# A change to a kernel

A Trainium2 kernel in raw Bass. Each change is traced through the code before it is run; then its result is given, and at the end why.

## The inputs

The reference program's inputs, by name, type and shape:

~~~text
x: float32 [8, 512, 2048]
ctx_4096: float32 [8, 512, 2048]
L0_ffn_W: float32 [2048, 2048]
L0_ffn_bias: float32 [2048]
L0_ffn_A: float32 [16, 16, 2048]
L0_ffn_Bf: float32 [16, 2048, 16]
L0_ffn_coeffs: float32 [16]
L0_ffn_scales: float32 [16]
~~~

## The kernel

This version passes the check below. Parts that the changes do not touch are left out, as marked.

~~~python
from contextlib import ExitStack
import numpy as np
import concourse.bass as bass
from concourse import mybir
F32 = mybir.dt.float32
F16 = mybir.dt.float16
I32 = mybir.dt.int32
ALU = mybir.AluOpType
ACT = mybir.ActivationFunctionType
AX = mybir.AxisListType
T = 128
BATCH, L, D = 8, 512, 2048
TB = L // T
WC = 512
CH = 256
CHUNKS = D // CH
N = BATCH * CHUNKS
SUB = CH // T
XB, VB, LB = 3, 2, 5
LAG, KQ, WR = 14, 4, 3
UNFOLD_FROM = 8
PW, PREPARED = 4, 8
TOPK = int(2 * np.log(L))
KEPT2 = TOPK - 8
NEG = -3.0e38
EPS = 1e-5
ROWS = BATCH * L
TILES = ROWS // T
OT = D // T
DB = D // T
EXPERTS, RANK = 16, 16
ER = EXPERTS * RANK // T
W_SCALE = 2.0 ** 14
H_SCALE = 2.0 ** 10
LAG_SCALE = 2.0 ** 12
EXP_BITS = 0x7F800000
INV_BITS = 0x7F000000
ROOT_BITS = 0x5F3759DF
LINKS, TILE_LINKS, ROOT_LINKS = 12, 9, 14
def position_order():
    p = np.arange(T)
    return np.concatenate([p, 2 * T - 1 - p, 2 * T + p, L - 1 - p])
def lag_order():
    n = np.arange(1, T)
    return np.concatenate([[T], n, [0], 2 * T - n])
# ... lines 46 to 77 left out
def lags_of(weights):
    return weights.rearrange("p (h a l) -> p h a l", h=2, a=2)
def at_least(engine, sem, value):
    if isinstance(value, int) and value <= 0:
        return
    engine.wait_ge(sem, value)
def wait_apart(nc, engine, sem, value, cell):
    at_least(engine, sem, value)
    nc.vector.memset(cell, 0.0)
# ... lines 87 to 120 left out
class Shared:
    def __init__(self, nc, ctx, x, values, consts):
        sb = lambda name, shape, dt=F32: ctx.enter_context(nc.sbuf_tensor(name, shape, dt))
        sem = lambda name: ctx.enter_context(nc.semaphore(name))
# ... lines 125 to 139 left out
    def load_x(self, sp, n):
        sp.dma_start(self.xs[n % XB][:, :, :], chunk_of(self.x, n)).then_inc(self.x_in[n % XB], 16)
    def load_v(self, sp, n):
        sp.dma_start(self.vs[n % VB][:, :, :], chunk_of(self.values, n)).then_inc(self.v_in[n % VB], 16)
        sp.dma_start(self.last[n % LB][:, :], last_row_of(self.values, n).partition_broadcast(T)
                     ).then_inc(self.last_in[n % LB], 16)
    def load_fold(self, sp):
        sp.dma_start(self.fold[:], self.consts["fold"]).then_inc(self.const_in[0], 16)
    def load_matrices(self, sp):
        for name, dst in (("inv", self.inv), ("lags", self.lags), ("ident16", self.ident16), ("out", self.outm)):
            sp.dma_start(dst[:], self.consts[name]).then_inc(self.const_in[1], 16)
def columns_of(n):
    return slice((n % CHUNKS) * CH, (n % CHUNKS + 1) * CH)
def chunk_of(dram, n):
    return dram[n // CHUNKS, :, columns_of(n)].rearrange("(k p) d -> p k d", p=T)
def parts_of(dram, n):
    return dram[n // CHUNKS, :, :, columns_of(n)].rearrange("k p d -> p k d")
def last_row_of(dram, n):
    return dram[n // CHUNKS, 3 * T, columns_of(n)]
def flow(nc, shared, x, W, A, Bf, coeffs, scales, parts, x1s, hrow, bias, whi, wlo, wscale, out):
# ... lines 160 to 162 left out
    part_rows = parts.rearrange("b k p d -> (b k p) d")
    windows = CHUNKS * (BATCH - 1) + LAG + CHUNKS
    with ExitStack() as ctx:
        sb = lambda name, shape, dt=F32: ctx.enter_context(nc.sbuf_tensor(name, shape, dt))
        sem = lambda name: ctx.enter_context(nc.semaphore(name))
# ... lines 168 to 175 left out
        with ExitStack() as early:
            pre = lambda name, shape, dt=F32: early.enter_context(nc.sbuf_tensor(name, shape, dt))
# ... lines 178 to 185 left out
        attn = sb("f_attn", [T, D])
# ... lines 187 to 200 left out
        rows = [sb(f"a_rows{i}", [T, D]) for i in range(2)]
# ... lines 202 to 236 left out
        ps = ctx.enter_context(nc.psum_tensor("a_ps", [T, 4, 2, CH], F32))
        f_ps = ctx.enter_context(nc.psum_tensor("f_ps", [T, TB, WC], F32))
# ... lines 239 to 290 left out
        f_raised = sem("a_f_raised")
        parts_out = sem("a_parts_out")
        rows_in = [sem(f"a_rows_in{i}") for i in range(2)]
        rows_summed = sem("a_rows_summed")
# ... lines 295 to 306 left out
        b_weighted = sem("p_b_weighted")
        delta_mm = sem("p_delta_mm")
        pw_added = sem("p_w_added")
        pw_link = sem("p_link")
        pw_scale_known = sem("p_w_scale_known")
        pw_scaled = sem("p_w_scaled")
        p_hi_done = sem("p_hi_done")
        p_lo_done = sem("p_lo_done")
        pw_summed = sem("p_w_summed")
        p_hi_turned = sem("p_hi_turned")
        p_lo_turned = sem("p_lo_turned")
        p_hi_out = sem("p_hi_out")
        p_lo_out = sem("p_lo_out")
        scale_out = sem("p_scale_out")
        x_bn_done = sem("p_bn_done")
        x_mv_done = sem("p_mv_done")
        x_var_done = sem("p_var_done")
        x_link = sem("p_x_link")
        w_in = [sem(f"f_w_in{i}") for i in range(WR)]
        w_read = sem("f_w_read")
        h_in = [sem(f"f_h_in{i}") for i in range(4)]
        h_out = sem("f_h_out")
        x1_out = sem("f_x1_out")
        attn_in = sem("f_attn_in")
        row_added = sem("f_row_added")
        bn_done = sem("f_bn_done")
        mv_done = sem("f_mv_done")
        f_var_done = sem("f_var_done")
        f_link = sem("f_link")
        f_gain_done = sem("f_gain_done")
        f_shift_done = sem("f_shift_done")
        h_done = sem("f_h_done")
        hi_done = sem("f_hi_done")
        hi_copied = sem("f_hi_copied")
        lo_done = sem("f_lo_done")
        product_mm = sem("f_product_mm")
        y_done = sem("f_y_done")
        y_added = sem("f_y_added")
        x1p_in = sem("f_x1p_in")
        scale_in = sem("f_scale_in")
        bias_in = sem("f_bias_in")
        bias_added = sem("f_bias_added")
        out_out = sem("f_out_out")
        block = ctx.enter_context(nc.Block())
        def stats_tile(w):
            if 1 <= w <= 4:
                return w - 1
            if w >= 5 and (w - 5) % CHUNKS < 4 and (w - 5) // CHUNKS < BATCH - 2:
                return TB * ((w - 5) // CHUNKS + 1) + (w - 5) % CHUNKS
            return None
        def rows_job(w):
            return sum(stats_tile(i) is not None or row_tile(i) is not None for i in range(w % 2, w + 1, 2))
        def row_tile(w):
            if w >= 9 and (w - 9) % CHUNKS < 4 and (w - 9) // CHUNKS < BATCH:
                return TB * ((w - 9) // CHUNKS) + (w - 9) % CHUNKS
            return None
        def product_window(w):
            b, i = divmod(w - LAG, CHUNKS)
            return (b, i) if 0 <= b < BATCH else None
        def folded_once(n):
            return UNFOLD_FROM <= n < LAG
        def turned_by_dma(n):
            at = product_window(n)
            return n < N and at is not None
        def halved_odd(n):
            return turned_by_dma(n)
        def odd_joins(n):
            return SUB * sum(halved_odd(i) for i in range(n))
        def dma_turns(n):
            return sum(turned_by_dma(i) for i in range(n))
        def finished_group(w):
            at = product_window(w - 1)
            return 4 * at[0] + at[1] // 2 if at and at[1] % 2 else None
        @block.sync
        def _(sp):
            def load_x(n):
                if n < N:
                    at_least(sp, q_mm, 2 * (n - XB + 1))
                    shared.load_x(sp, n)
            def load_v(n):
                if n >= N:
                    return
                at_least(sp, v_mm, 2 * (n - VB + 1))
                at_least(sp, z_added, n - LB + 1)
                shared.load_v(sp, n)
            def load_rows(w):
                m, r = stats_tile(w), row_tile(w)
                if m is None and r is None:
                    return
                at_least(sp, rows_done, sum(stats_tile(i) is not None for i in range(w - 1)))
                at_least(sp, lo_done, sum(row_tile(i) is not None for i in range(w - 1)))
                at_least(sp, pw_summed, 2 * min(w - 2, PREPARED))
                source = r if m is None else m + TB
                sp.dma_start(rows[w % 2][:, :], x_rows[source * T:(source + 1) * T, :]).then_inc(rows_in[w % 2], 16)
            def load_attn(r, early):
                if r >= TILES:
                    return
                at_least(sp, row_added, r)
                if r == 0 and early:
                    sp.wait_ge(delta_mm, TB * OT)
                cols = slice(0, D) if r % TB else slice(0, D - CH) if early else slice(D - CH, D)
                sp.wait_ge(parts_out, 16 * (CHUNKS * (r // TB + 1) - (r % TB == 0 and early)))
                sp.dma_start(attn[:, cols], part_rows[r * T:(r + 1) * T, cols]).then_inc(attn_in, 16)
            def store_parts(n):
                sp.wait_ge(out_moved, n + 1)
                sp.dma_start(parts_of(parts, n), so[:, :, :]).then_inc(parts_out, 16)
            def turn_weights(n):
                at_least(sp, w0_mm, 2 * n)
                for part, written in enumerate((scaled, w_low)):
                    sp.wait_ge(written, SUB * (n + 1))
                    sp.dma_start_transpose(w_lag[:, part, :, :], w_row[:, part, :, :].rearrange("p g l -> p (g l)")
                                           ).then_inc(w_dma, 16)
            def store_x1(w, r):
                sp.wait_ge(row_added, r + 1)
                sp.dma_start(x1s[r * T:(r + 1) * T, :], rows[w % 2][:, :]).then_inc(x1_out, 16)
            def store_h(r):
                sp.wait_ge(hi_done, r + 1)
                sp.dma_start(hrow[0, r * T:(r + 1) * T, :], row_hi[:, :]).then_inc(h_out, 16)
                sp.wait_ge(lo_done, r + 1)
                sp.dma_start(hrow[1, r * T:(r + 1) * T, :], row_lo[:, :]).then_inc(h_out, 16)
            def unit_read(u):
                g, q = u // 4, u % 4
                if u < 0:
                    return
                if q == 3:
                    sp.wait_ge(product_mm, TB * (g + 1))
                else:
                    sp.wait_ge(w_read, 3 * g + q + 1)
            def load_weights(u):
                if u >= 16 * BATCH:
                    return
                unit_read(u - WR)
                o, q = u % 16 // 4, u % 4
                for dst, source in ((w_hi, whi), (w_lo, wlo)):
                    sp.dma_start(dst[u % WR][:, :, :, :].rearrange("p a k o -> p (a k o)"),
                                 source[:, o, q].rearrange("p a k o -> p (a k o)")).then_inc(w_in[u % WR], 16)
            def load_h(b, q):
                if b >= BATCH:
                    return
                unit_read(16 * (b - 1) + 12 + q)
                sp.wait_ge(h_out, 32 * TB * (b + 1))
                cols = slice(q * KQ * T, (q + 1) * KQ * T)
                for dst, part in ((h_hi, 0), (h_lo, 1)):
                    sp.dma_start_transpose(dst[q][:, :, :], hrow[part, b * L:(b + 1) * L, cols]).then_inc(h_in[q], 16)
            def load_group(g):
                if g >= 4 * BATCH:
                    return
                b, cols = g // 4, slice(g % 4 * WC, (g % 4 + 1) * WC)
                at_least(sp, y_done, TB * g)
                sp.dma_start(scale_sb[:, :], wscale[cols].partition_broadcast(T)).then_inc(scale_in, 16)
                at_least(sp, bias_added, g)
                sp.dma_start(bias_sb[:, :], bias[cols].partition_broadcast(T)).then_inc(bias_in, 16)
                at_least(sp, out_out, 16 * g)
                sp.wait_ge(x1_out, 16 * TB * (b + 1))
                sp.dma_start(x1p[:, :, :], x1s[b * L:(b + 1) * L, cols].rearrange("(i p) d -> p i d", p=T)
                             ).then_inc(x1p_in, 16)
            def store_group(g):
                b, cols = g // 4, slice(g % 4 * WC, (g % 4 + 1) * WC)
                if g == 4 * BATCH - 1:
                    for t in range(TB):
                        sp.wait_ge(y_added, TB * g + t + 1)
                        sp.dma_start(out[b, t * T:(t + 1) * T, cols], x1p[:, t, :]).then_inc(out_out, 16)
                    return
                sp.wait_ge(y_added, TB * (g + 1))
                sp.dma_start(out[b, :, cols].rearrange("(i p) d -> p i d", p=T), x1p[:, :, :]).then_inc(out_out, 16)
            def load_tile(n):
                if n >= OT:
                    return
                if n < 2:
                    sp.wait_ge(x_bn_done, TB)
                elif n < PW:
                    sp.wait_ge(b_packed, 2 * ER)
                else:
                    sp.wait_ge(p_lo_done, n - PW + 1)
                sp.dma_start(w_sb[:, n % PW, :], W[n * T:(n + 1) * T, :]).then_inc(pw_in[n % PW], 16)
            def turn_high(n):
                sp.wait_ge(p_hi_done, n + 1)
                at_least(sp, p_hi_out, 16 * (n - 1))
                sp.dma_start_transpose(p_hi_t[n % 2][:, :, :], p_hi[n % 2][:, :]).then_inc(p_hi_turned, 16)
            def turn_low(n):
                sp.wait_ge(p_lo_done, n + 1)
                at_least(sp, p_lo_out, 16 * n)
                sp.dma_start_transpose(p_lo_t[:, :, :], p_lo[n % 2][:, :]).then_inc(p_lo_turned, 16)
            def tile_of(dram, n):
                return dram[:, n // TB, :, n % TB].rearrange("p q k o -> p q (k o)")
            def store_high(n):
                sp.wait_ge(p_hi_turned, 16 * (n + 1))
                sp.dma_start(tile_of(whi, n), p_hi_t[n % 2][:, :, :].rearrange("p (q k) o -> p q (k o)", k=KQ)
                             ).then_inc(p_hi_out, 16)
            def store_low(n):
                sp.wait_ge(p_lo_turned, 16 * (n + 1))
                sp.dma_start(tile_of(wlo, n), p_lo_t[:, :, :].rearrange("p (q k) o -> p q (k o)", k=KQ)
                             ).then_inc(p_lo_out, 16)
            def load_first_rows(k, dst):
                sp.dma_start(dst, x_rows[k * T:(k + 1) * T, :]).then_inc(px_in[k], 16)
            load_first_rows(0, rows[0][:, :])
            load_first_rows(1, rows[1][:, :])
            load_first_rows(2, w_sb[:, 0, :])
            load_first_rows(3, w_sb[:, 1, :])
# ... lines 506 to 511 left out
            shared.load_x(sp, 1)
            sp.dma_start(b_in_sb, Bf.rearrange("e (p i) r -> p e (i r)", i=OT)).then_inc(b_in, 16)
            per = EXPERTS // ER
            for h in range(ER):
                for vec, dst in ((coeffs, mix), (scales, mix2)):
                    part = vec[h * per:(h + 1) * per].unsqueeze(1).broadcast_to([per, RANK])
                    sp.dma_start(dst[:, h:h + 1], part.unsqueeze(2)).then_inc(mix_in, 16)
            load_x(2)
            sp.dma_start(a_sb[:, :, :], A.rearrange("(h e) r d -> (e r) h d", h=ER)).then_inc(a_in, 16)
            for n in range(2):
                load_tile(n)
            load_rows(1)
            load_v(2)
            for n in range(2, PW):
                load_tile(n)
            for w in range(windows + 1):
                r, g, at = row_tile(w), finished_group(w), product_window(w)
                made = 1 < w <= PREPARED + 1
                unit = 2 * (w - LAG)
                if 0 < w <= PREPARED:
                    load_rows(w + 1)
                load_x(w + 3)
                if r is not None and r % TB == 0:
                    load_attn(r, False)
                if made:
                    turn_high(2 * w - 4)
                if at:
                    load_weights(unit + 2)
                if at and at[1] == 0 and at[0] > 0:
                    for q in range(2, 4):
                        load_h(at[0], q)
                if g is not None:
                    store_group(g)
                    load_group(g + 1)
                if row_tile(w - 1) is not None:
                    store_h(row_tile(w - 1))
                if w > PREPARED:
                    load_rows(w + 1)
                if at and at[1] == 7:
                    for q in range(2):
                        load_h(at[0] + 1, q)
                if r is not None:
                    store_x1(w, r)
                    if r % TB < TB - 1:
                        load_attn(r + 1, True)
                if made:
                    store_high(2 * w - 4)
                    turn_low(2 * w - 4)
                    load_tile(2 * w - 4 + PW)
                    turn_high(2 * w - 3)
                    store_low(2 * w - 4)
                if w == LAG - 1:
                    sp.wait_ge(p_hi_out, 16 * OT)
                    sp.wait_ge(p_lo_out, 16 * OT)
                    sp.wait_ge(scale_out, 16 * OT)
                    load_weights(0)
                    load_weights(1)
                    load_group(0)
                if turned_by_dma(w):
                    turn_weights(w)
                if at:
                    load_weights(unit + 3)
                load_v(w + 3)
                if w == LAG - 1:
                    for q in range(4):
                        load_h(0, q)
                if made:
                    store_high(2 * w - 3)
                if 1 < w <= PREPARED:
                    turn_low(2 * w - 3)
                    load_tile(2 * w - 3 + PW)
                    store_low(2 * w - 3)
                if w == PREPARED + 2:
                    turn_low(OT - 1)
                    store_low(OT - 1)
                if PREPARED + 1 <= w < PREPARED + 1 + TB:
                    for n in range(TB * (w - PREPARED - 1), TB * (w - PREPARED)):
                        sp.dma_start(wscale[n * T:(n + 1) * T].unsqueeze(1), down[:, n:n + 1]).then_inc(scale_out, 16)
                if 1 <= w <= N:
                    store_parts(w - 1)
                if w >= CHUNKS and w % CHUNKS == 0 and w // CHUNKS <= BATCH:
                    load_attn(TB * (w // CHUNKS - 1), True)
            sp.wait_ge(out_out, 16 * (4 * BATCH - 1 + TB))
        @block.tensor
        def _(pe):
            def fold_matmul(pair, j, k, source):
                return nc.tensor.matmul(ps[:, pair, j, :], fold[:, k, :], source, start=True, stop=True)
            def fold_two(pair, j, terms):
                for i, (k, source) in enumerate(terms):
                    mm = nc.tensor.matmul(ps[:, pair, j, :], fold[:, k, :], source, start=(i == 0), stop=(i == 1))
                return mm
            def values(n):
                pe.wait_ge(v_folded, n + 1)
                at_least(pe, w0_used, 2 * (n - 1))
                if folded_once(n):
                    fold_two(2, 0, ((0, tv[:, 0, :]), (0, tv[:, 1, :])))
                    fold_two(2, 1, ((2, tv[:, 2, :]), (4, tv[:, 3, :]))).then_inc(v_mm, 1)
                    fold_two(3, 0, ((1, tv[:, 2, :]), (1, tv[:, 3, :])))
                    fold_two(3, 1, ((3, tv[:, 0, :]), (5, tv[:, 1, :]))).then_inc(v_mm, 1)
                    return
# ... lines 612 to 616 left out
            def upper(n):
                pe.wait_ge(v_moved, n + 1)
                fold_matmul(2, 0, 0, tv[:, 1, :])
                fold_matmul(2, 1, 2, tv[:, 3, :]).then_inc(u_mm, 1)
                pe.wait_ge(v_patched, n + 1)
                fold_matmul(3, 0, 1, tv[:, 3, :])
                fold_matmul(3, 1, 3, tv[:, 1, :]).then_inc(u_mm, 1)
            def queries(n):
                pe.wait_ge(q_folded, n + 1)
                q = xs[n % XB]
                if n < 2:
                    pe.wait_ge(u_moved, n + 1)
                else:
                    pe.wait_ge(out_moved, n - 1)
                fold_matmul(2, 0, 0, q[:, 0, :])
# ... lines 632 to 636 left out
            def lags(pair, h, mm_done):
                sums, differences = 2 * h, 2 * h + 1
                for k in range(2):
                    for cls in range(2):
                        main = sums if cls == k else differences
                        out = ps[:, pair + k, cls, :]
                        extra = cls == 0
                        for constant, part in ((0, 0), (0, 1), (1, 0)):
                            mm = nc.tensor.matmul(out, lag_mat[:, constant, 2 * cls + k, :], w_lag[:, part, main::TB, :],
                                                  start=(constant + part == 0), stop=(constant == 1 and not extra))
                        if extra:
                            other = differences if k == 0 else sums
# ... lines 649 to 652 left out
            def turn_weights(n):
                for part, written in enumerate((scaled, w_low)):
                    turned = ps[:, part, :, :].rearrange("p j c -> p (j c)").bitcast(F16)
                    pe.wait_ge(w_low, SUB * (n + 1))
                    pe.wait_ge(written, SUB * (n + 1))
                    for i in range(SUB * TB):
                        mm = nc.tensor.transpose(turned[:, i * T:(i + 1) * T],
                                                 w_row[:, part, i // TB, i % TB * T:(i % TB + 1) * T],
                                                 shared.ident16[:, :])
                    mm.then_inc(w_turned, 1)
            def upper_lags(n):
                if turned_by_dma(n):
                    pe.wait_ge(w_dma, 32 * dma_turns(n + 1))
                else:
                    pe.wait_ge(w_moved, 2 * (n + 1 - dma_turns(n + 1)))
                lags(0, 1, w1_mm)
            def lower_lags(n):
                if n + 1 < N:
                    pe.wait_ge(q_used, 2 * (n + 2))
                else:
                    pe.wait_ge(out_moved, n)
                lags(2, 0, w0_mm)
# ... lines 675 to 690 left out
            def output(n):
                if n + 2 < N:
                    pe.wait_ge(u_moved, n + 3)
                    pe.wait_ge(u_patched, n + 3)
                else:
                    pe.wait_ge(w0_used, 2 * (n + 1))
                pe.wait_ge(z_added, n + 1)
                for j, z in enumerate((zu, zf)):
                    for i, (k0, s0, k1, s1) in enumerate(((0, 0, 3, 3), (2, 1, 1, 2))):
                        nc.tensor.matmul(ps[:, 2 + j, i, :], outm[:, k0, :], z[:, s0, :], start=True, stop=False)
                        mm = nc.tensor.matmul(ps[:, 2 + j, i, :], outm[:, k1, :], z[:, s1, :], start=False, stop=True)
                    mm.then_inc(out_mm, 1)
# ... lines 703 to 727 left out
            def turn_b(h):
                at_least(pe, b_weighted, h)
                turned_b = f_ps[:, :, :].rearrange("p a (i o) -> p (a i) o", o=T)
                for i in range(OT):
                    if i % 8 == 0:
                        pe.wait_ge(b_packed, 2 * h + i // 8 + 1)
                    packed = b_sb[2 * h + i // 8].rearrange("p a (i o) -> p (a i) o", o=T)
                    mm = nc.tensor.transpose(turned_b[:, i, :], packed[:, i % 8, :], ident)
                mm.then_inc(b_turned, 1)
            def delta(n, j):
                at_least(pe, pw_added, TB * (n - 1) + j + 1)
                for h in range(ER):
                    mm = nc.tensor.matmul(f_ps[:, j, :], bt_sb[:, h, n * T:(n + 1) * T],
                                          a_sb[:, h, j * WC:(j + 1) * WC], start=(h == 0), stop=(h == ER - 1))
                mm.then_inc(delta_mm, 1)
            def fill(w, at, i):
                if i < 3 and 1 <= w <= PREPARED:
                    delta(2 * w - 2, i + 1)
                if 3 <= i < 7 and 1 <= w <= PREPARED:
                    delta(2 * w - 1, i - 3)
                if i == 7 and w < PREPARED:
                    delta(2 * w, 0)
                product(at, i)
# ... lines 751 to 791 left out
        def _(act):
            def copy(out, source, **how):
                return nc.scalar.activation(out, source, ACT.Copy, **how)
            def normalise(n):
                if n >= N:
                    return
                act.wait_ge(shared.x_in[n % XB], 16 * (n // XB + 1))
                at_least(act, stat_done, n // CHUNKS)
                gain = stat[:, n // CHUNKS % 2]
                for k in range(TB):
                    op = nc.scalar.activation(xs[n % XB][:, k, :], xs[n % XB][:, k, :], ACT.Identity,
                                              bias=gain[:, 1, k:k + 1], scale=gain[:, 0, k:k + 1])
                op.then_inc(q_normed, 1)
            def double_last(n):
                if n >= N:
                    return
                act.wait_ge(shared.last_in[n % LB], 16 * (n // LB + 1))
                at_least(act, v_lowered, n)
                copy(twice[:, :], last[n % LB][:, :], scale=2.0).then_inc(doubled, 1)
            def raise_upper(n):
                act.wait_ge(w1_used, 2 * (n + 1))
                copy(tu[0:1, 0, :], last[n % LB][0:1, :], scale=L * LAG_SCALE).then_inc(u_raised, 1)
            def raise_lower(n):
                act.wait_ge(w0_used, 2 * (n + 1))
                copy(tf[0:1, 0, :], last[n % LB][0:1, :], scale=L * LAG_SCALE).then_inc(f_raised, 1)
# ... lines 817 to 829 left out
            def move_spectrum(n, dst, mm, moved, patched):
                act.wait_ge(mm, 2 * n + 1)
                copy(dst[:, 4:6, :], ps[:, 2, :, :])
                copy(dst[:, 0:2, :], ps[:, 2, :, :]).then_inc(moved, 1)
                act.wait_ge(mm, 2 * n + 2)
                copy(dst[:, 2, :], ps[:, 3, 0, :], scale=rows_but_0[:, 0:1])
                copy(dst[:, 3, :], ps[:, 3, 1, :])
                act.wait_ge(moved, n + 1)
                copy(dst[0:1, 4, :], ps[0:1, 3, 0, :]).then_inc(patched, 1)
            def move_values(n):
                at_least(act, w0_used, 2 * (n - 1))
                move_spectrum(n, vk[n % 2], v_mm, v_moved, v_patched)
            def move_upper(n):
                move_spectrum(n, uk[n % 2], u_mm, u_moved, u_patched)
            def move_lags(n):
                at_least(act, w0_mm, 2 * n)
                for part in range(2):
                    act.wait_ge(w_turned, 2 * (n - dma_turns(n)) + part + 1)
                    copy(w_lag[:, part, :, :].rearrange("p i c -> p (i c)"),
                         ps[:, part, :, :].rearrange("p j c -> p (j c)").bitcast(F16)).then_inc(w_moved, 1)
            def part_corr(n):
                at_least(act, out_moved, n - 1)
                for g in range(SUB):
                    act.wait_ge(corr_mm, SUB * n + g + 1)
                    if halved_odd(n):
                        copy(side[:, g, T:2 * T], corr[:, g, 3 * T:4 * T])
                        copy(side[:, g, 0:1], corr[:, g, 2 * T:2 * T + 1]).then_inc(odd_moved, 1)
                    else:
                        copy(side[:, g, :], corr[:, g, 2 * T:4 * T]).then_inc(odd_moved, 1)
            def exponents(n):
                at_least(act, kept, SUB * n)
                for g in range(SUB):
                    act.wait_ge(max_negated, SUB * n + g + 1)
                    act.wait_ge(corr_mm, SUB * (n + 1))
                    nc.scalar.activation(wts[:, g, :], corr[:, g, :], ACT.Exp, bias=minus_max[:, g:g + 1]
                                         ).then_inc(exp_done, 1)
            def copy_far(n):
                for g in range(SUB):
                    act.wait_ge(kept, SUB * n + g + 1)
                    copy(side[:, g, :].rearrange("p (h l) -> p h l", h=2), lags_of(corr[:, g, :])[:, :, 1, :]
                         ).then_inc(far_copied, 1)
            def scale(n):
                at_least(act, w_turned, 2 * (n - dma_turns(n)))
                at_least(act, w_dma, 32 * dma_turns(n))
                for g in range(SUB):
                    act.wait_ge(share_known, SUB * n + g + 1)
                    act.wait_ge(lags_folded, SUB * n + g + 1)
                    copy(w_row[:, 0, g, :], corr[:, g, :], scale=share[:, g:g + 1]).then_inc(scaled, 1)
            def copy_output(n):
                act.wait_ge(out_mm, 2 * (n + 1))
                at_least(act, out_moved, n)
                act.wait_ge(lags_folded, SUB * min(n + 2, N))
                copy(skew[:, :, :], ps[:, 2:4, 1, :]).then_inc(out_copied, 1)
            def row_normalise(w, r):
                act.wait_ge(f_shift_done, r + 1)
                act.wait_ge(x1_out, 16 * (r + 1))
                nc.scalar.activation(rows[w % 2][:, :], rows[w % 2][:, :], ACT.Identity, bias=f_shift[:, 0:1],
                                     scale=f_gain[:, 0:1]).then_inc(h_done, 1)
            def row_high(w, r):
                act.wait_ge(h_done, r + 1)
                at_least(act, h_out, 32 * r)
                copy(row_hi[:, :], rows[w % 2][:, :]).then_inc(hi_done, 1)
                if r < TB:
                    act.wait_ge(hi_done, r + 1)
                    at_least(act, lo_done, r)
                    copy(f_ps[:, :, :].rearrange("p a c -> p (a c)"), row_hi[:, :]).then_inc(hi_copied, 1)
            def tile_sums(w, n):
                act.wait_ge(pw_added, TB * (n + 1))
                at_least(act, pw_scale_known, n - 1)
                act.wait_ge(rows_done, w)
                at_least(act, pw_summed, n)
                nc.scalar.activation(rows[w % 2][:, :], w_sb[:, n % PW, :], ACT.Abs, accum_out=sums_w[n % 2][:, :]
                                     ).then_inc(pw_summed, 1)
            def tile_scaled(n):
                q = n % PW
                act.wait_ge(pw_scale_known, n + 1)
                copy(w_sb[:, q, :], w_sb[:, q, :], scale=up[n % 2][:, 0:1]).then_inc(pw_scaled, 1)
            def tile_high(n):
                act.wait_ge(pw_scaled, n + 1)
                at_least(act, p_hi_turned, 16 * (n - 1))
                at_least(act, p_lo_done, n - 1)
                copy(p_hi[n % 2][:, :], w_sb[:, n % PW, :]).then_inc(p_hi_done, 1)
# ... lines 912 to 964 left out
        def _(pool):
            def pairs(t):
                return t.rearrange("p (a j) c -> p j a c", j=2)
            def add(whole, part, op):
                return nc.gpsimd.tensor_tensor(whole, whole, part, op)
            def fold_values(n):
                if n >= N:
                    return
                v = vs[n % VB]
                pool.wait_ge(shared.v_in[n % VB], 16 * (n // VB + 1))
                at_least(pool, u_mm, 2 * n)
                by_half = pairs(v[:, :, :])
                nc.gpsimd.tensor_tensor(tv[:, 0:2, :], by_half[:, 0], by_half[:, 1], ALU.add).then_inc(v_paired, 1)
                pool.wait_ge(v_paired, n + 1)
                pool.wait_ge(doubled, n + 1)
                add(tv[:, 0:2, :], twice[:, :].unsqueeze(1).broadcast_to([T, 2, CH]), ALU.subtract
                    ).then_inc(v_lowered, 1)
                pool.wait_ge(v_lowered, n + 1)
                halved = nc.gpsimd.tensor_tensor(tv[:, 2:4, :], by_half[:, 0], by_half[:, 1], ALU.subtract)
                if folded_once(n):
                    halved.then_inc(v_folded, 1)
                    return
                halved.then_inc(v_halved, 1)
                pool.wait_ge(v_halved, n + 1 - sum(folded_once(i) for i in range(n)))
                by_half = pairs(tv[:, :, :])
                nc.gpsimd.tensor_tensor(v[:, 0:2, :], by_half[:, 0], by_half[:, 1], ALU.add)
                nc.gpsimd.tensor_tensor(v[:, 2:4, :], by_half[:, 0], by_half[:, 1], ALU.subtract
                                        ).then_inc(v_folded, 1)
            def fold_queries(n):
                if n >= N:
                    return
                q = xs[n % XB]
                pool.wait_ge(q_normed, n + 1)
                at_least(pool, q_folded, n)
                nc.gpsimd.tensor_tensor(tq[:, 0:2, :], q[:, 0:2, :], q[:, 2:4, :], ALU.add)
                nc.gpsimd.tensor_tensor(tq[:, 2:4, :], q[:, 0:2, :], q[:, 2:4, :], ALU.subtract
                                        ).then_inc(q_halved, 1)
                pool.wait_ge(q_halved, n + 1)
                by_half = pairs(tq[:, :, :])
                nc.gpsimd.tensor_tensor(q[:, 0:2, :], by_half[:, 0], by_half[:, 1], ALU.add)
                nc.gpsimd.tensor_tensor(q[:, 2:4, :], by_half[:, 0], by_half[:, 1], ALU.subtract
                                        ).then_inc(q_folded, 1)
            def add_products(n):
                pool.wait_ge(q_used, 2 * (n + 1))
                add(prod[:, 0:2, :], term[:, 0:2, :], ALU.add).then_inc(prod_added, 1)
                nc.gpsimd.tensor_tensor(prod[:, 2:4, :], term[:, 2:4, :], prod[:, 2:4, :], ALU.subtract
                                        ).then_inc(prod_added, 1)
            def add_upper(n):
                pool.wait_ge(w1_used, 2 * (n + 1))
                add(zu[:, 2:4, :], tu[:, 2:4, :], ALU.subtract)
                pool.wait_ge(u_raised, n + 1)
                add(zu[:, 0:2, :], tu[:, 0:2, :], ALU.add).then_inc(zu_added, 1)
            def add_lower(n):
                pool.wait_ge(w0_used, 2 * (n + 1))
                add(zv[:, 0:2, :], tw[:, 0:2, :], ALU.add)
                add(zv[:, 2:4, :], tw[:, 2:4, :], ALU.subtract).then_inc(z_paired, 1)
                add(zf[:, 2:4, :], tf[:, 2:4, :], ALU.subtract)
                pool.wait_ge(f_raised, n + 1)
                add(zf[:, 0:2, :], tf[:, 0:2, :], ALU.add)
                pool.wait_ge(z_paired, n + 1)
                pool.wait_ge(zu_added, n + 1)
                add(zu[:, 0:2, :], zv[:, 0:2, :], ALU.add)
                add(zu[:, 2:4, :], zv[:, 2:4, :], ALU.add).then_inc(z_added, 1)
            def add_row(w, r):
                pool.wait_ge(rows_in[w % 2], 16 * rows_job(w))
                pool.wait_ge(attn_in, 16 * (r + r // TB + 2))
                add(rows[w % 2][:, :], attn[:, :], ALU.add).then_inc(row_added, 1)
            def add_bias(g):
                pool.wait_ge(x1p_in, 16 * (g + 1))
                pool.wait_ge(bias_in, 16 * (g + 1))
                add(x1p[:, :, :], bias_sb[:, :].unsqueeze(1).broadcast_to([T, TB, WC]), ALU.add
                    ).then_inc(bias_added, 1)
            def add_group(g):
                pool.wait_ge(bias_added, g + 1)
                for t in range(TB):
                    pool.wait_ge(y_done, TB * g + t + 1)
                    add(x1p[:, t, :], y[:, t, :], ALU.add).then_inc(y_added, 1)
            nc.gpsimd.memset(rows_but_0[:, :], 1.0).then_inc(mask_set, 1)
            pool.wait_ge(mask_set, 1)
            nc.gpsimd.memset(rows_but_0[0:1, :], 0.0).then_inc(mask_set, 1)
            def tile_low(n):
                pool.wait_ge(p_hi_done, n + 1)
                at_least(pool, p_lo_turned, 16 * (n - 1))
                nc.gpsimd.tensor_tensor(p_lo[n % 2][:, :], w_sb[:, n % PW, :], p_hi[n % 2][:, :], ALU.subtract
                                        ).then_inc(p_lo_done, 1)
            fold_values(0)
# ... lines 1051 to 1054 left out
            for w in range(windows + 1):
                r, g, at = row_tile(w), finished_group(w), product_window(w)
                if 0 < w < N:
                    add_products(w)
                if g is not None:
                    add_group(g)
                if 1 <= w <= N:
                    add_upper(w - 1)
                if 1 <= w <= N:
                    add_lower(w - 1)
                if r is not None:
                    add_row(w, r)
                if w == PREPARED + 2:
                    tile_low(OT - 1)
                if 1 < w <= PREPARED + 1:
                    tile_low(2 * w - 4)
                fold_queries(w + 2)
                fold_values(w + 2)
                if 1 < w <= PREPARED:
                    tile_low(2 * w - 3)
                if at and at[1] % 2 == 1:
                    add_bias(4 * at[0] + at[1] // 2)
        @block.vector
        def _(dve):
            def product(out, a, b):
                return nc.vector.tensor_tensor(out, a, b, ALU.mult)
            def twice_over(spectrum):
                return spectrum.rearrange("p j c -> p (j c)").unsqueeze(1).broadcast_to([T, 2, 2 * CH])
            def paired(blocks):
                return blocks.rearrange("p (a j) c -> p a (j c)", a=2)
            def four_over(spectrum):
                return spectrum.rearrange("p j c -> p (j c)").unsqueeze(1).unsqueeze(1).broadcast_to([T, 2, 2, 2 * CH])
            def both(blocks):
                return blocks.rearrange("p b (a j) c -> p b a (j c)", a=2)
            def multiply_queries(n):
                v = vk[n % 2]
                dve.wait_ge(v_patched, n + 1)
                at_least(dve, corr_mm, SUB * n)
                at_least(dve, kept, SUB * n)
                at_least(dve, z_added, n - 1)
                dve.wait_ge(q_mm, 2 * n + 1)
                product(paired(prod[:, :, :]), twice_over(ps[:, 2, :, :]), paired(v[:, 0:4, :])).then_inc(q_used, 1)
                dve.wait_ge(q_mm, 2 * n + 2)
                product(paired(term), twice_over(ps[:, 3, :, :]), paired(v[:, 2:6, :])).then_inc(q_used, 1)
            def multiply_upper(n):
                u = uk[n % 2]
                at_least(dve, out_mm, 2 * n)
                dve.wait_ge(w1_mm, 2 * n + 1)
                dve.wait_ge(u_patched, n + 1)
                product(paired(zu[:, :, :]), twice_over(ps[:, 0, :, :]), paired(u[:, 0:4, :])).then_inc(w1_used, 1)
                dve.wait_ge(w1_mm, 2 * n + 2)
                product(paired(tu[:, :, :]), twice_over(ps[:, 1, :, :]), paired(u[:, 2:6, :])).then_inc(w1_used, 1)
            def multiply_lower(n):
                at_least(dve, z_added, n)
                dve.wait_ge(w0_mm, 2 * n + 1)
                product(both(zvf[:, :, :, :]), four_over(ps[:, 2, :, :]), both(vu[n % 2][:, :, 0:4, :])
                        ).then_inc(w0_used, 1)
                dve.wait_ge(w0_mm, 2 * n + 2)
                dve.wait_ge(prod_added, 2 * min(n + 2, N))
                product(both(twf[:, :, :, :]), four_over(ps[:, 3, :, :]), both(vu[n % 2][:, :, 2:6, :])
                        ).then_inc(w0_used, 1)
            def part_corr(n):
                for g in range(SUB):
                    dve.wait_ge(odd_moved, SUB * n + g + 1)
                    if halved_odd(n):
                        sines, near, far = corr[:, g, 2 * T + 1:3 * T], side[:, g, 1:T], side[:, g, T + 1:2 * T]
                        nc.vector.tensor_tensor(near, sines, far, ALU.subtract)
                        nc.vector.tensor_tensor(far, sines, far, ALU.add).then_inc(odd_joined, 1)
                        dve.wait_ge(odd_joined, odd_joins(n) + g + 1)
                    even, odd = corr[:, g, 0:2 * T], corr[:, g, 2 * T:4 * T]
                    nc.vector.tensor_tensor(odd, even, side[:, g, :], ALU.subtract)
                    nc.vector.tensor_tensor(even, even, side[:, g, :], ALU.add).then_inc(corr_folded, 1)
            def largest(n):
                for g in range(SUB):
                    wait_apart(nc, dve, corr_folded, SUB * n + g + 1, idle[:, 7 * g:7 * g + 1])
                    nc.vector.max(top_a[:, g, :], corr[:, g, :]).then_inc(top_a_found, 1)
                for g in range(SUB):
                    dve.wait_ge(top_a_found, SUB * n + g + 1)
                    nc.vector.tensor_scalar(minus_max[:, g:g + 1], top_a[:, g, 0:1], -1.0, None, ALU.mult
                                            ).then_inc(max_negated, 1)
# ... lines 1135 to 1164 left out
            def weights_low(n):
                for g in range(SUB):
                    dve.wait_ge(scaled, SUB * n + g + 1)
                    dve.wait_ge(lags_folded, SUB * n + g + 1)
                    nc.vector.scalar_tensor_tensor(out=w_row[:, 1, g, :], in0=corr[:, g, :], scalar=share[:, g:g + 1],
                                                   in1=w_row[:, 0, g, :], op0=ALU.mult, op1=ALU.subtract
                                                   ).then_inc(w_low, 1)
            def close_statistics(w):
                m = stats_tile(w - 1)
                if m is None or m % TB < TB - 1:
                    return
                of = m // TB + 1
                gain, columns = stat[:, of % 2, :, :], slice((m - TB + 1) % (2 * TB), m % (2 * TB) + 1)
                dve.wait_ge(rows_done, m + 1)
                dve.wait_ge(q_normed, CHUNKS * (of - 1))
                link, base = root_link, ROOT_LINKS * (of - 1)
                nc.vector.scalar_tensor_tensor(out=s_veps[:, :], in0=squares[:, columns], scalar=1.0 / D, in1=eps4[:, :],
# ... lines 1182 to 1185 left out
                for i in range(3):
# ... lines 1187 to 1190 left out
                    nc.vector.tensor_tensor(s_sq[:, :], s_sq[:, :], s_root[:, :], ALU.mult).then_inc(link, 1)
                    dve.wait_ge(link, at + 4)
                    nc.vector.scalar_tensor_tensor(out=s_sq[:, :], in0=s_sq[:, :], scalar=-0.5, in1=three_halves[:, :],
                                                   op0=ALU.mult, op1=ALU.add).then_inc(link, 1)
                    dve.wait_ge(link, at + 5)
                    nc.vector.tensor_tensor(gain[:, 0, :] if i == 2 else s_root[:, :], s_root[:, :], s_sq[:, :], ALU.mult
                                            ).then_inc(link, 1)
                dve.wait_ge(link, base + ROOT_LINKS)
                nc.vector.tensor_tensor(gain[:, 1, :], minus_mean[:, columns], gain[:, 0, :], ALU.mult
                                        ).then_inc(stat_done, 1)
            def part_output(n):
                dve.wait_ge(out_copied, n + 1)
                at_least(dve, parts_out, 16 * n)
                by_sign = so[:, :, :].rearrange("p (j s) c -> p s j c", s=2)
                even, odd = ps[:, 2:4, 0, :], skew[:, :, :]
                nc.vector.tensor_tensor(by_sign[:, 0], even, odd, ALU.add)
                nc.vector.tensor_tensor(by_sign[:, 1], even, odd, ALU.subtract).then_inc(out_moved, 1)
            def row_statistics(w, r):
                dve.wait_ge(row_added, r + 1)
                for j in range(4):
                    op = nc.vector.bn_stats(f_bn[:, j, :], rows[w % 2][:, j * WC:(j + 1) * WC])
                op.then_inc(bn_done, 1)
                wait_apart(nc, dve, bn_done, r + 1, idle[:, 6:7])
                nc.vector.bn_aggr(f_mv[:, :], f_bn[:, :, :].rearrange("p a s -> p (a s)")).then_inc(mv_done, 1)
                dve.wait_ge(mv_done, r + 1)
                nc.vector.tensor_scalar(f_veps[:, :], f_mv[:, 1:2], EPS, None, ALU.add).then_inc(f_var_done, 1)
            def row_gain(r):
                dve.wait_ge(f_var_done, r + 1)
                inverse_root_of_tile(nc, dve, f_veps[:, :], f_root[:, :], f_sq[:, :], f_gain[:, :], H_SCALE, f_link,
                                     TILE_LINKS * r).then_inc(f_gain_done, 1)
                dve.wait_ge(f_gain_done, r + 1)
                nc.vector.tensor_scalar(f_shift[:, :], f_mv[:, 0:1], f_gain[:, 0:1], -1.0, ALU.mult, ALU.mult
                                        ).then_inc(f_shift_done, 1)
            def row_low(w, r):
                dve.wait_ge(hi_done, r + 1)
                at_least(dve, h_out, 32 * r)
                high = row_hi[:, :]
                if r < TB:
                    dve.wait_ge(hi_copied, r + 1)
                    high = f_ps[:, :, :].rearrange("p a c -> p (a c)")
                nc.vector.tensor_tensor(row_lo[:, :], rows[w % 2][:, :], high, ALU.subtract).then_inc(lo_done, 1)
            def scale_group(g):
                dve.wait_ge(scale_in, 16 * (g + 1))
                for t in range(TB):
                    dve.wait_ge(product_mm, TB * g + t + 1)
                    at_least(dve, y_added, TB * (g - 1) + t + 1)
                    product(y[:, t, :], f_ps[:, t, :], scale_sb[:, :]).then_inc(y_done, 1)
            def first_statistics(k, source):
                dve.wait_ge(px_in[k], 16)
                for j in range(4):
                    op = nc.vector.bn_stats(x_bn[k][:, j, :], source[:, j * WC:(j + 1) * WC])
                op.then_inc(x_bn_done, 1)
# ... lines 1243 to 1256 left out
            def weigh(h):
                dve.wait_ge(b_turned, h + 1)
                by_row = bt_sb[:, h, :].rearrange("e (p i) -> e i p", i=OT)
                nc.vector.tensor_scalar(by_row, f_ps[:, :, :].rearrange("p a (i o) -> p (a i) o", o=T), mix[:, h:h + 1],
                                        None, ALU.mult).then_inc(b_weighted, 1)
            def tile_add(n, j):
                if j == 0:
                    dve.wait_ge(pw_in[n % PW], 16 * (n // PW + 1))
                dve.wait_ge(delta_mm, TB * n + j + 1)
                part = w_sb[:, n % PW, j * WC:(j + 1) * WC]
                nc.vector.tensor_tensor(part, part, f_ps[:, j, :], ALU.add).then_inc(pw_added, 1)
# ... lines 1268 to 1335 left out
def program(nc, x, values, W, bias, A, Bf, coeffs, scales, consts, out):
    parts = nc.dram_tensor("parts_scratch", [BATCH, 4, T, D], F32, kind="Internal").ap()
    x1s = nc.dram_tensor("x1_scratch", [ROWS, D], F32, kind="Internal").ap()
    hrow = nc.dram_tensor("h_scratch", [2, ROWS, D], F16, kind="Internal").ap()
    whi = nc.dram_tensor("whi_scratch", [T, D // WC, DB // KQ, TB, KQ, T], F16, kind="Internal").ap()
    wlo = nc.dram_tensor("wlo_scratch", [T, D // WC, DB // KQ, TB, KQ, T], F16, kind="Internal").ap()
    wscale = nc.dram_tensor("wscale_scratch", [D], F32, kind="Internal").ap()
    with ExitStack() as ctx:
        shared = Shared(nc, ctx, x, values, consts)
        flow(nc, shared, x, W, A, Bf, coeffs, scales, parts, x1s, hrow, bias, whi, wlo, wscale, out)
_INS = ["x", "ctx_4096", "L0_ffn_W", "L0_ffn_bias", "L0_ffn_A", "L0_ffn_Bf", "L0_ffn_coeffs", "L0_ffn_scales"]
def kernel(**inputs):
# ... lines 1348 to 1351 left out
    for name in _INS:
# ... lines 1353 to 1357 left out
        args.append(nc.dram_tensor(f"in_{name}_dram", a.shape, mybir.dt.from_np(a.dtype), kind="ExternalInput").ap())
    for name, a in transform_matrices().items():
        a = np.ascontiguousarray(a if a.dtype == np.float16 else a.astype(np.float32))
        arrays[f"const_{name}_dram"] = a
        consts[name] = nc.dram_tensor(f"const_{name}_dram", a.shape, mybir.dt.from_np(a.dtype), kind="ExternalInput").ap()
    out = nc.dram_tensor("out_0_dram", (BATCH, L, D), F32, kind="ExternalOutput").ap()
# ... lines 1364 to 1367 left out
~~~

## The check

Each version is built for the chip and then run in the instruction-level simulator with its race detector on. The run must end, and the outputs must be finite and agree with the reference within bounds. A version can fail by a data race, a semaphore race, a deadlock, NaN or inf, wrong values, a read of memory that it has not written, or a refusal by the build. The simulator fills memory that was never written with NaN and refuses most reads of bytes that still belong to an earlier tile.

## Change 1, to the kernel above

~~~diff
--- before.py
+++ after.py
@@ -327,8 +327,7 @@
         h_in = [sem(f"f_h_in{i}") for i in range(4)]
         h_out = sem("f_h_out")
         x1_out = sem("f_x1_out")
-        attn_in = sem("f_attn_in")
-        row_added = sem("f_row_added")
+        row_added = [sem(f"f_row_added{i}") for i in range(2)]
         bn_done = sem("f_bn_done")
         mv_done = sem("f_mv_done")
         f_var_done = sem("f_var_done")
@@ -398,15 +397,6 @@
                 at_least(sp, pw_summed, 2 * min(w - 2, PREPARED))
                 source = r if m is None else m + TB
                 sp.dma_start(rows[w % 2][:, :], x_rows[source * T:(source + 1) * T, :]).then_inc(rows_in[w % 2], 16)
-            def load_attn(r, early):
-                if r >= TILES:
-                    return
-                at_least(sp, row_added, r)
-                if r == 0 and early:
-                    sp.wait_ge(delta_mm, TB * OT)
-                cols = slice(0, D) if r % TB else slice(0, D - CH) if early else slice(D - CH, D)
-                sp.wait_ge(parts_out, 16 * (CHUNKS * (r // TB + 1) - (r % TB == 0 and early)))
-                sp.dma_start(attn[:, cols], part_rows[r * T:(r + 1) * T, cols]).then_inc(attn_in, 16)
             def store_parts(n):
                 sp.wait_ge(out_moved, n + 1)
                 sp.dma_start(parts_of(parts, n), so[:, :, :]).then_inc(parts_out, 16)
@@ -417,7 +407,7 @@
                     sp.dma_start_transpose(w_lag[:, part, :, :], w_row[:, part, :, :].rearrange("p g l -> p (g l)")
                                            ).then_inc(w_dma, 16)
             def store_x1(w, r):
-                sp.wait_ge(row_added, r + 1)
+                sp.wait_ge(row_added[w % 2], 16 * (r // 2 + 1))
                 sp.dma_start(x1s[r * T:(r + 1) * T, :], rows[w % 2][:, :]).then_inc(x1_out, 16)
             def store_h(r):
                 sp.wait_ge(hi_done, r + 1)
@@ -531,8 +521,6 @@
                 if 0 < w <= PREPARED:
                     load_rows(w + 1)
                 load_x(w + 3)
-                if r is not None and r % TB == 0:
-                    load_attn(r, False)
                 if made:
                     turn_high(2 * w - 4)
                 if at:
@@ -552,8 +540,6 @@
                         load_h(at[0] + 1, q)
                 if r is not None:
                     store_x1(w, r)
-                    if r % TB < TB - 1:
-                        load_attn(r + 1, True)
                 if made:
                     store_high(2 * w - 4)
                     turn_low(2 * w - 4)
@@ -589,8 +575,6 @@
                         sp.dma_start(wscale[n * T:(n + 1) * T].unsqueeze(1), down[:, n:n + 1]).then_inc(scale_out, 16)
                 if 1 <= w <= N:
                     store_parts(w - 1)
-                if w >= CHUNKS and w % CHUNKS == 0 and w // CHUNKS <= BATCH:
-                    load_attn(TB * (w // CHUNKS - 1), True)
             sp.wait_ge(out_out, 16 * (4 * BATCH - 1 + TB))
         @block.tensor
         def _(pe):
@@ -1027,8 +1011,9 @@
                 add(zu[:, 2:4, :], zv[:, 2:4, :], ALU.add).then_inc(z_added, 1)
             def add_row(w, r):
                 pool.wait_ge(rows_in[w % 2], 16 * rows_job(w))
-                pool.wait_ge(attn_in, 16 * (r + r // TB + 2))
-                add(rows[w % 2][:, :], attn[:, :], ALU.add).then_inc(row_added, 1)
+                pool.wait_ge(parts_out, 16 * CHUNKS * (r // TB + 1))
+                nc.gpsimd.dma_start(rows[w % 2][:, :], part_rows[r * T:(r + 1) * T, :], accum_op=ALU.add
+                                    ).then_inc(row_added[w % 2], 16)
             def add_bias(g):
                 pool.wait_ge(x1p_in, 16 * (g + 1))
                 pool.wait_ge(bias_in, 16 * (g + 1))
@@ -1206,7 +1191,7 @@
                 nc.vector.tensor_tensor(by_sign[:, 0], even, odd, ALU.add)
                 nc.vector.tensor_tensor(by_sign[:, 1], even, odd, ALU.subtract).then_inc(out_moved, 1)
             def row_statistics(w, r):
-                dve.wait_ge(row_added, r + 1)
+                dve.wait_ge(row_added[w % 2], 16 * (r // 2 + 1))
                 for j in range(4):
                     op = nc.vector.bn_stats(f_bn[:, j, :], rows[w % 2][:, j * WC:(j + 1) * WC])
                 op.then_inc(bn_done, 1)
~~~

### Trace

1. The hunks in order.
   - Semaphores: `attn_in` goes. `row_added` becomes a list of two, so the semaphore count stays the same.
   - SP: `load_attn` goes, with its waits on `row_added`, `delta_mm` (64) and `parts_out`, and its increments of `attn_in`.
   - SP `store_x1`: now waits for `row_added[w % 2] >= 16 * (r // 2 + 1)`.
   - SP main loop: the three `load_attn` calls go.
   - Pool `add_row`: waits on `parts_out` for `16 * CHUNKS * (r // TB + 1)`, then issues an accumulating DMA from `part_rows` (DRAM) into `rows[w % 2]`, adding 16 to `row_added[w % 2]`.
   - DVE `row_statistics`: the same new wait as `store_x1`.
   - The buffer `attn` stays allocated. Nothing new is allocated.

2. Does the count `16 * (r // 2 + 1)` match the slot? `row_tile(w)` gives r=0..3 at w=9..12, r=4..7 at w=17..20, and r=28..31 at w=65..68. The slots for r=0,1,2,3 are 1,0,1,0. w=17 is odd, so r=4 uses slot 1. Even r always uses slot 1 and odd r slot 0. For r=0,2,4 on slot 1 the targets are 16,32,48, with one DMA each. For r=31 on slot 0 the target is 256, and 16 odd tiles give 16*16=256. The counts agree.

3. Is the new instruction legal? It is issued from `nc.gpsimd`, and the Trainium skill's DMA page ties per-element accumulate to the GpSimd software path. Source and destination are both F32, `[128, 2048]`, contiguous in the last dimension. The destination is SBUF, with partitions in dimension 0. A row has 2048 elements, which equals the stated element maximum of the collective-compute unit. No element is named twice. No PSUM operand is involved.

4. Can the accumulate overlap the load of the same slot? Pool runs `pool.wait_ge(rows_in[w % 2], 16 * rows_job(w))` first. For w=9, slot 1 had jobs at w=1,3,5,7,9, which makes 5, so the wait is for 80. The full count means the x row has landed before the DMA is issued. The skill warns that an accumulate beside another access of the same bytes loses data, so the other accessors follow.

5. Accessors after it. `store_x1` on SP waits for `row_added[w % 2]` before it reads. `row_statistics` on DVE waits for the same full count before `bn_stats`. `row_normalise` on ACT waits for `f_shift_done`, which descends from those statistics, and for `x1_out`. `row_low` follows `hi_done`. All of them follow completion of the accumulate rather than its issue.

6. Accessors before it. The first use of slot 1 as a row is w=9, loaded by SP in iteration 8 after `pw_summed >= 14`, so tile sums of windows 1..7 are finished. Window 8's sums write slot 0, and `load_rows(10)` waits for 16. The load therefore comes after the scratch writes, and the accumulate after the load.

7. Can two accumulates share one semaphore in flight? For r and r+2, w and w+2: `load_rows(w + 2)` runs in iteration w+1 and waits for `lo_done` to count row tiles up to window w. `lo_done` for r needs `row_statistics(r)`, which needs accumulate r complete. SP itself has passed `store_x1(w, r)` in iteration w, before that load. Pool issues r+2 only after `rows_in` of that load. Across a batch (r=2 at w=11, r=4 at w=17) the stats loads in between keep the same order. Both waiters are past value k before increments toward k+16 begin. This closes the semaphore race.

8. Is the DRAM source complete? r=0 reads rows 0..127 of batch 0 across all 2048 columns, written by `store_parts(0..7)`. The wait is 128. Could a later store fill in for an earlier one? `part_output(n)` waits for `parts_out >= 16 * n`, and `store_parts(n)` waits for `out_moved >= n + 1`, so only one store is in flight and 128 means all eight have landed. Middle: r=12 at w=33 waits for 512, which is chunks 0..31 of batches 0..3. Last: r=28..31 wait for 1024, all 64 stores. `parts` is never rewritten.

9. Does the new Pool wait close a cycle? At w=9 Pool waits for store 7, which SP issues at the end of iteration 8 after `out_moved >= 8`. `output(7)` needs `z_added >= 8`, from Pool's `add_lower(7)` in its iteration 8. Neither needs Pool to pass `add_row(9, 0)`. At w=65 the last store is SP's iteration 64. Before the change, Pool's `attn_in` target of 32 at r=0 already required SP to see the same 128, so the new wait is no stronger. SP's `store_x1(9, 0)` waits for Pool, as it did through the old `row_added`.

10. What else hung on SP's removed `delta_mm >= 64`? `attn` is allocated after the `early` stack, so the wait could protect reused bytes; nothing shown writes `attn` now. Other buffers might lie there. The SP loads at w=13 (`load_weights`, `load_group`, `load_h`) follow `p_hi_out` and `p_lo_out` at 16*OT, which need all 16 tiles added and hence every `delta_mm`. The early writers are `row_hi`, `row_lo` and the copy into `f_ps` at r=0. That copy also has to follow DVE's last `tile_add` read of `f_ps`, which the old SP wait on `delta_mm` did not give, since it covered only the matmuls. An order through DVE's own stream would cover the matmuls too, because `tile_add` waits for `delta_mm`. DVE's main loop and the allocations are left out, so the point stays a residual doubt.

11. Did the removed SP waits keep `x1_out` serial? `row_normalise` waits for 16*(r+1). `store_x1(w + 1)` comes after `store_h(r)` in iteration w+1, which waits for `hi_done >= r + 1`, itself after `x1_out >= 16*(r+1)`. Two x1 stores are never in flight together. The removed waits were not what held this.

12. The removed `row_added` waits in `load_attn` guarded only the reuse of `attn`. No printed line still names `attn_in` or uses `row_added` as a scalar. The software descriptor rings need their SBUF carveout. No other Pool DMA is printed, and the setup inside `kernel` is left out, so nothing more follows about that.

13. Values: x plus parts in fp32, one addition per element, as the former `tensor_tensor` gave. Store, statistics and normalisation all read the summed row.

14. Weighing: slot counts, source completion, destination ordering and semaphore reuse all close on printed lines. The riskiest access is the accumulate into `rows[w % 2]`. It is closed before by `rows_in`, and after by the full `row_added` count in `store_x1` and `row_statistics`. Residual doubt lies in the unseen overlay of early buffers and in the descriptor scratch. The forecast is a pass.

Verdict before the run: it passes the check (chance of passing: 80 in 100).

### Result

The version passed the check.

## Why change 1 passed

A near version failed with a semaphore race:

~~~text
SemaphoreRace: Pool (I-20950) increments semaphore 215:f_row_added from 480 to 496 and is not ordered after SP (I-2089)'s wait for it >= 480, which can be met by Pool (I-20947) (incremented it to 480) and also by this update: on hardware the wait may pass after either.
~~~

From that version to this one:

~~~diff
--- before.py
+++ after.py
@@ -328,5 +328,5 @@
         h_out = sem("f_h_out")
         x1_out = sem("f_x1_out")
-        row_added = sem("f_row_added")
+        row_added = [sem(f"f_row_added{i}") for i in range(2)]
         bn_done = sem("f_bn_done")
         mv_done = sem("f_mv_done")
@@ -408,5 +408,5 @@
                                            ).then_inc(w_dma, 16)
             def store_x1(w, r):
-                sp.wait_ge(row_added, 16 * (r + 1))
+                sp.wait_ge(row_added[w % 2], 16 * (r // 2 + 1))
                 sp.dma_start(x1s[r * T:(r + 1) * T, :], rows[w % 2][:, :]).then_inc(x1_out, 16)
             def store_h(r):
@@ -1014,5 +1014,5 @@
                 pool.wait_ge(parts_out, 16 * CHUNKS * (r // TB + 1))
                 nc.gpsimd.dma_start(rows[w % 2][:, :], part_rows[r * T:(r + 1) * T, :], accum_op=ALU.add
-                                    ).then_inc(row_added, 16)
+                                    ).then_inc(row_added[w % 2], 16)
             def add_bias(g):
                 pool.wait_ge(x1p_in, 16 * (g + 1))
@@ -1192,5 +1192,5 @@
                 nc.vector.tensor_tensor(by_sign[:, 1], even, odd, ALU.subtract).then_inc(out_moved, 1)
             def row_statistics(w, r):
-                dve.wait_ge(row_added, 16 * (r + 1))
+                dve.wait_ge(row_added[w % 2], 16 * (r // 2 + 1))
                 for j in range(4):
                     op = nc.vector.bn_stats(f_bn[:, j, :], rows[w % 2][:, j * WC:(j + 1) * WC])
~~~

The weakest place is that one accumulate may be issued before SP has waited for the one before it. In SP's iteration w, `load_rows(w + 1)` stands before `store_x1(w, r)`, so `rows_in` does not hold the next `add_row` behind that wait.

The near version counted every accumulate on a single `row_added`. The message shows it: 480 is 16 × 30, tile r = 29 at w = 66, and the move to 496 is r = 30 at w = 67. Pool's later update was not ordered after SP's wait for 480. The deciding rule is in the message, and the Trainium skill's DMA page agrees: two DMAs in flight on one semaphore can fill each other's count, so each in-flight slot needs its own.

`then_inc(row_added[w % 2], 16)` puts neighbouring row tiles on different semaphores. The next DMA on the same one is r + 2 or later. Its row load is issued after SP has passed `store_x1(w, r)`. `load_rows` also waits for `lo_done` through window w, which follows DVE's `row_statistics`. Targets `16 * (r // 2 + 1)` match, ending at 256 for r = 30 and r = 31.

The earlier kernel was protected differently: a Pool compute instruction raised `row_added` by 1, and no DMA did. SP also issued `load_attn(r + 1, True)` or a later `load_attn` only after `store_x1(w, r)`, so Pool's wait on `attn_in` held the next add behind SP's wait; the change removed that order.

The trace in hindsight. The forecast was right. Step 7 decided it: it follows r to r + 2 through `load_rows`, `lo_done` and `store_x1`, exactly the order that the near version lacked between r and r + 1. Step 2 supplies the matching counts, and steps 4, 5 and 8 close the destination and the DRAM source. Step 10 left the reuse of early buffers and of `f_ps` open because DVE's loop and the allocations are left out; step 12 left the descriptor carveout open. The pass shows that the check found no fault in either, but settles nothing about the carveout on a chip.

To carry over. When an engine's add becomes a DMA that raises a semaphore, check whether the next DMA on that semaphore can be issued both before every waiter has passed the previous count and before the increments that make up that count have arrived; if it can, give each in-flight slot its own semaphore and recount the targets per slot.
